# A change to a kernel

A Trainium2 kernel in Tile for eight cores. Each change is traced through the code before it is run; then its result is given, and at the end why.

## The inputs

From the reference program:

~~~python
kernel_name = 'mk_sandwich_d1_jaxref_r8_7b3f67'
_drawn_inputs = setup_float32
def setup_float32(seed: int=0):
    np.random.seed(seed)
    _w = jnp.asarray
    def _L0_attn_setup():
        import jax, jax.numpy as jnp
        import numpy as np
        B, S, D, H, HD = (2, 256, 128, 16, 64)
        key = jax.random.key(0)
        ks = jax.random.split(key, 5)
        sc = 1.0 / np.sqrt(D)
        return {'x': jax.random.normal(ks[0], (B, S, D), jnp.float32), 'Wq': jax.random.normal(ks[1], (D, H, HD), jnp.float32) * sc, 'bq': jnp.zeros((H, HD), jnp.float32), 'Wk': jax.random.normal(ks[2], (D, H, HD), jnp.float32) * sc, 'bk': jnp.zeros((H, HD), jnp.float32), 'Wv': jax.random.normal(ks[3], (D, H, HD), jnp.float32) * sc, 'bv': jnp.zeros((H, HD), jnp.float32), 'Wo': jax.random.normal(ks[4], (H, HD, D), jnp.float32) * (1.0 / np.sqrt(H * HD)), 'bo': jnp.zeros((D,), jnp.float32)}
    _L0_attn_in = _L0_attn_setup()
    def _L0_ffn_setup():
        import jax, jax.numpy as jnp
        import numpy as np
        D_MODEL, D_FF, RANK = (128, 512, 32)
        B, S = (4, 512)
        key = jax.random.key(0)
        ks = jax.random.split(key, 7)
        return {'x': jax.random.normal(ks[0], (B, S, D_MODEL), dtype=jnp.float32), 'U1': jax.random.normal(ks[1], (D_MODEL, RANK), dtype=jnp.float32) * 0.02, 'V1': jax.random.normal(ks[2], (RANK, D_FF), dtype=jnp.float32) * 0.02, 'b1': jnp.zeros((D_FF,), dtype=jnp.float32), 'U2': jax.random.normal(ks[3], (D_FF, RANK), dtype=jnp.float32) * 0.02, 'V2': jax.random.normal(ks[4], (RANK, D_MODEL), dtype=jnp.float32) * 0.02, 'b2': jnp.zeros((D_MODEL,), dtype=jnp.float32)}
    _L0_ffn_in = _L0_ffn_setup()
    _d = {'L0_attn_x': _L0_attn_in['x'], 'L0_attn_Wq': _L0_attn_in['Wq'], 'L0_attn_bq': _L0_attn_in['bq'], 'L0_attn_Wk': _L0_attn_in['Wk'], 'L0_attn_bk': _L0_attn_in['bk'], 'L0_attn_Wv': _L0_attn_in['Wv'], 'L0_attn_bv': _L0_attn_in['bv'], 'L0_attn_Wo': _L0_attn_in['Wo'], 'L0_attn_bo': _L0_attn_in['bo'], 'L0_ffn_U1': _L0_ffn_in['U1'], 'L0_ffn_V1': _L0_ffn_in['V1'], 'L0_ffn_b1': _L0_ffn_in['b1'], 'L0_ffn_U2': _L0_ffn_in['U2'], 'L0_ffn_V2': _L0_ffn_in['V2'], 'L0_ffn_b2': _L0_ffn_in['b2']}
    _x0 = _d['L0_attn_x']
    _d['L0_attn_x'] = jax.random.normal(jax.random.fold_in(jax.random.key(0), 1), (2, 2048, 128), dtype=_x0.dtype)
    del _x0
    return _d
def setup_float32(seed=0):
    import zlib
    import numpy as np
    out = dict(_drawn_inputs(seed))
    spreads = {'L0_attn_bq': (0.0, 0.269),
     'L0_attn_bk': (0.0, 0.8),
     'L0_attn_bv': (0.0, 0.1),
     'L0_attn_bo': (0.0, 0.1),
     'L0_ffn_b1': (0.0, 0.408),
     'L0_ffn_b2': (0.0, 0.1)}
    factors = {'L0_ffn_U1': 8.0, 'L0_ffn_V1': 8.0, 'L0_ffn_U2': 3.36, 'L0_ffn_V2': 2.795}
    for name, (base, spread) in spreads.items():
        noise = np.random.default_rng([zlib.crc32(name.encode()), seed]).standard_normal(out[name].shape)
        drawn = base * np.exp(spread * noise) if base else spread * noise
        out[name] = jnp.asarray(drawn.astype(out[name].dtype))
    for name, factor in factors.items():
        out[name] = (out[name] * factor).astype(out[name].dtype)
    return out
def setup_inputs():
    return {k: jnp.asarray(v).astype(jnp.bfloat16) for k, v in setup_float32(0).items()}
~~~

## The kernel

This version passes the check below.

~~~python
import concourse.bass as bass
import concourse.tile as tile
from concourse import mybir
from concourse.masks import make_identity
F32 = mybir.dt.float32
BF16 = mybir.dt.bfloat16
I32 = mybir.dt.int32
OP = mybir.AluOpType
AF = mybir.ActivationFunctionType
AX = mybir.AxisListType
EPS = 1e-5
NB, S, D, H, HD, FF = 2, 2048, 128, 16, 64, 512
QB = 512
NT = S // QB
KT = S // 128
NCH = NB * NT
NF = NCH // 2
def input_shard_spec():
    heads = ("core_a", "core_b", "hbm")
    return {
        "L0_attn_Wq": (None, heads, None),
        "L0_attn_Wk": (None, heads, None),
        "L0_attn_Wv": (None, heads, None),
        "L0_attn_bq": (heads, None),
        "L0_attn_bk": (heads, None),
        "L0_attn_bv": (heads, None),
    }
class Kernel:
    def __init__(self, tc, ins, out):
        self.tc, self.nc, self.ins, self.out = tc, tc.nc, ins, out
    def build(self):
        tc = self.tc
        with (
            tc.sbuf_pool(name="consts", bufs=1) as self.const,
            tc.sbuf_pool(name="acts", bufs=1) as self.acts,
            tc.sbuf_pool(name="work", bufs=2) as self.work,
            tc.sbuf_pool(name="small", bufs=3) as self.small,
            tc.sbuf_pool(name="pp", bufs=18) as self.pp,
            tc.sbuf_pool(name="tree", bufs=14) as self.tree,
            tc.psum_pool(name="ps_s", bufs=2) as self.ps_s,
            tc.psum_pool(name="ps_acc", bufs=1) as self.ps_acc,
            tc.psum_pool(name="ps_m", bufs=2) as self.ps_m,
        ):
            with tc.manual_schedule():
                self.attention()
    def load_x(self, eng, b, g):
        t = self.const.tile([128, 4, D], BF16, name=f"xg{b}_{g}")
        eng.dma_start(
            out=t[:], in_=self.ins["L0_attn_x"][b, g * QB : (g + 1) * QB, :].rearrange("(p n) d -> p n d", n=4)
        )
        self.xg[b, g] = t
    def load_first(self):
        nc, const, ins = self.nc, self.const, self.ins
        self.xg, self.w, self.bqk = {}, {}, {}
        def weight(eng, nm):
            wt = const.tile([128, 128], BF16, name=f"w{nm}")
            eng.dma_start(out=wt[:], in_=ins["L0_attn_W" + nm].rearrange("d h k -> d (h k)"))
            self.w[nm] = wt
        def bias(eng, nm):
            bt = const.tile([128, 1], BF16, name=f"b{nm}")
            eng.dma_start(out=bt[:], in_=ins["L0_attn_b" + nm].rearrange("h (k o) -> (h k) o", o=1))
            self.bqk[nm] = bt
        self.load_x(nc.sync, 0, 0)
        weight(nc.scalar, "k")
        weight(nc.scalar, "q")
        bias(nc.sync, "k")
        bias(nc.sync, "q")
        self.load_x(nc.scalar, 0, 1)
        self.rows = const.tile([1, 128 + 128 + 128 + 512], BF16, name="rows")
        self.bo = self.rows[:, 128:256]
        self.b2 = self.rows[:, 256:384]
        self.b1 = self.rows[:, 384:896]
        weight(nc.scalar, "v")
        self.bvb = const.tile([128, 128], BF16, name="bvb")
        nc.sync.dma_start(
            out=self.bvb[:], in_=ins["L0_attn_bv"].rearrange("(o h) k -> o (h k)", o=1).broadcast_to([128, 128])
        )
        self.load_x(nc.sync, 0, 2)
        self.load_x(nc.sync, 0, 3)
        for g in range(NT):
            self.load_x(nc.sync, 1, g)
    def first_consts(self):
        nc, const = self.nc, self.const
        self.ident = const.tile([128, 128], BF16, name="ident")
        make_identity(nc, self.ident[:])
        self.nhalf = const.tile([128, 16], F32, name="nhalf")
        nc.gpsimd.memset(self.nhalf[:], -0.5)
        self.ones = const.tile([1, 128], BF16, name="ones")
        nc.gpsimd.memset(self.ones[:], 1.0)
        self.onec = const.tile([128, 1], BF16, name="onec")
        nc.gpsimd.memset(self.onec[:], 1.0)
    def load_late(self):
        nc, const, ins = self.nc, self.const, self.ins
        q = nc.sync
        self.wo0 = const.tile([128, 8, D], BF16, name="wo0")
        q.dma_start(out=self.wo0[:], in_=ins["L0_attn_Wo"].rearrange("(r h) k m -> (h k) r m", h=2))
        q.dma_start(out=self.bo, in_=ins["L0_attn_bo"].rearrange("(o k) -> o k", o=1))
        q.dma_start(out=self.b2, in_=ins["L0_ffn_b2"].rearrange("(o k) -> o k", o=1))
        q.dma_start(out=self.b1, in_=ins["L0_ffn_b1"].rearrange("(o k) -> o k", o=1))
        self.u1 = const.tile([128, 32], BF16, name="u1")
        q.dma_start(out=self.u1[:], in_=ins["L0_ffn_U1"][:, :])
        self.v1 = const.tile([32, FF], BF16, name="v1")
        q.dma_start(out=self.v1[:], in_=ins["L0_ffn_V1"][:, :])
        self.u2 = const.tile([128, 4, 32], BF16, name="u2")
        q.dma_start(out=self.u2[:], in_=ins["L0_ffn_U2"].rearrange("(f p) r -> p f r", p=128))
        self.v20 = const.tile([32, D], BF16, name="v20")
        q.dma_start(out=self.v20[:], in_=ins["L0_ffn_V2"][:, :])
        pid = q.partition_id()
        xr = ins["L0_attn_x"].rearrange("b (t p s) d -> (b t) s p d", s=8, p=64)
        self.xo = const.tile([128, NF, D], BF16, name="xo")
        for ch in range(NCH):
            f, cc = divmod(ch, 2)
            q.dma_start(
                out=self.xo[cc * 64 : cc * 64 + 64, f, :],
                in_=xr[ch, bass.ds(pid, 1), :, :].rearrange("s p d -> (s p) d"),
            )
    UNIT = 0.93
    def grab(self):
        while self.held >= 2:
            yield
        self.held += 1
    def pe(self, cost, ready=0.0):
        while ready > self.now + 0.6 or (self.pe_left < cost and not self.pe_left == self.PE_ROOM):
            yield
        self.pe_left -= cost
        return self.now + 0.6 + (self.PE_ROOM - self.pe_left) + 0.2
    PE_ROOM = 0.45
    def dv(self, cost, ready=0.0):
        while ready > max(self.qv, self.now) + 0.15 or self.qv > self.now + 1.3:
            yield
        self.qv = max(self.qv, self.now, ready) + cost
        return self.qv + 0.1
    def po(self, cost, ready=0.0):
        while ready > max(self.qg, self.now) + 0.3 or self.qg > self.now + 2.5:
            yield
        self.qg = max(self.qg, self.now, ready) + cost
        return self.qg + 0.1
    def until(self, ready):
        while ready > self.now:
            yield
    def drop(self):
        self.held -= 1
    def mm_tile(self, shape, dtype, name):
        return self.ps_m.tile(shape, dtype, name=name, tag="m")
    def centred(self, src, shape, name):
        nc, const = self.nc, self.const
        dst = const.tile(shape, BF16, name=name)
        n = shape[1] if len(shape) == 3 else 1
        m = const.tile([shape[0], n, 1], F32, name=name + "m")
        s3 = src if len(shape) == 3 else src.unsqueeze(1)
        d3 = dst[:] if len(shape) == 3 else dst[:].unsqueeze(1)
        nc.vector.tensor_reduce(out=m[:, :, 0], in_=s3, op=OP.add, axis=AX.X)
        nc.vector.scalar_tensor_tensor(
            d3, m[:].broadcast_to([shape[0], n, D]), -1.0 / D, s3, OP.mult, OP.add
        )
        return dst
    def prep_weights(self):
        nc, const = self.nc, self.const
        yield from self.dv(2.5)
        self.wo = self.centred(self.wo0[:], [128, 8, D], "wo")
        yield
        yield from self.dv(1.8)
        self.v2 = self.centred(self.v20[:], [32, D], "v2")
        self.bo_c = self.centred(self.bo, [1, D], "boc")
        self.b2_c = self.centred(self.b2, [1, D], "b2c")
        yield from self.grab()
        t = yield from self.pe(0.4)
        ps = self.mm_tile([32, 5, 128], BF16, "pt")
        nc.tensor.transpose(ps[:, 0, :], self.u1[:], self.ident[:])
        for f in range(4):
            nc.tensor.transpose(ps[:, 1 + f, :], self.u2[:, f, :], self.ident[:])
        ut = const.tile([32, 5, 128], BF16, name="ut")
        t = yield from self.dv(0.65, t)
        nc.vector.tensor_copy(ut[:], ps[:])
        self.drop()
        yield from self.grab()
        t1 = yield from self.pe(0.3, t)
        self.w1 = const.tile([128, FF], BF16, name="w1")
        ps = self.mm_tile([128, FF], F32, "pw1")
        nc.tensor.matmul(ps[:], lhsT=ut[:, 0, :], rhs=self.v1[:], start=True, stop=True)
        yield from self.dv(0.65, t1)
        nc.vector.tensor_copy(self.w1[:], ps[:])
        self.drop()
        yield from self.grab()
        t = yield from self.pe(0.4, t)
        self.w2 = const.tile([128, 4, D], BF16, name="w2")
        ps = self.mm_tile([128, 4, D], F32, "pw2")
        for f in range(4):
            nc.tensor.matmul(ps[:, f, :], lhsT=ut[:, 1 + f, :], rhs=self.v2[:], start=True, stop=True)
        yield from self.dv(0.65, t)
        nc.vector.tensor_copy(self.w2[:], ps[:])
        self.drop()
    def norm_stats(self, srcs, parts, tag):
        nc, sm, v = self.nc, self.small, self.nc.vector
        n = len(srcs)
        st = sm.tile([128, n, 6], F32, name="st", tag="st" + tag)
        mv = sm.tile([128, n, 2], F32, name="mv", tag="mv" + tag)
        r = sm.tile([128, 2, n], F32, name="rs", tag="rs" + tag)
        for i, s in enumerate(srcs):
            v.bn_stats(st[:parts, i, :], s)
        for i in range(n):
            v.bn_aggr(mv[:parts, i, :], st[:parts, i, :])
        v.tensor_scalar(r[:parts, 0, :], mv[:parts, :, 1], EPS, None, OP.add)
        nc.gpsimd.tensor_tensor(r[:parts, 1, :], r[:parts, 0, :], self.nhalf[:parts, :n], OP.pow)
        return mv[:parts, :, 0], r[:parts, 1, :]
    def neg_shift(self, mean, r, tag):
        nb = self.small.tile([128, 4], F32, name="nb", tag="nb" + tag)
        n = mean.shape[-1]
        self.nc.vector.scalar_tensor_tensor(nb[:, :n], mean, -1.0, r, OP.mult, OP.mult)
        return nb
    def group_stats(self, b, g):
        xg = self.xg[b, g]
        self.st[b, g] = self.norm_stats([xg[:, n, :] for n in range(4)], 128, "x")
    def group_nb(self, b, g):
        self.nb[b, g] = self.neg_shift(*self.st[b, g], "x")
    def group_norm(self, b, g, eng):
        r, nb = self.st[b, g][1], self.nb[b, g]
        xn = self.work.tile([128, 4, D], BF16, name="xn", tag="xn", bufs=4)
        for n in range(4):
            eng.tensor_scalar(
                xn[:, n, :], self.xg[b, g][:, n, :], r[:, n : n + 1], nb[:, n : n + 1], OP.mult, OP.add
            )
        self.xn[b, g] = xn
    def group_T(self, b, g):
        ps = self.mm_tile([128, 4, 128], BF16, "pxT")
        for n in range(4):
            self.nc.tensor.transpose(ps[:, n, :], self.xn[b, g][:, n, :], self.ident[:])
        return ps
    def group_T_evac(self, b, g, ps):
        dst = self.xnT[b][:, g * QB : (g + 1) * QB].rearrange("d (p n) -> d n p", n=4)
        self.nc.vector.tensor_copy(dst, ps[:])
    def proj_qk(self, b, g, nm):
        ps = self.mm_tile([128, QB], F32, "pqk")
        self.nc.tensor.matmul(
            ps[:], lhsT=self.w[nm][:], rhs=self.xnT[b][:, g * QB : (g + 1) * QB], start=True, stop=True
        )
        return ps
    def proj_qk_evac(self, b, g, nm, ps, on_act=False):
        dst = (self.qT if nm == "q" else self.kT)[b, g]
        self.ready.add((nm, b, g))
        if on_act:
            self.nc.scalar.activation(dst[:], ps[:], AF.Identity, bias=self.bqk[nm][:], scale=1.0)
        else:
            self.nc.vector.tensor_scalar(dst[:], ps[:], self.bqk[nm][:], None, OP.add)
    def proj_v(self, b, g):
        nc = self.nc
        ps = self.mm_tile([128, 4, 128], F32, "pv")
        for n in range(4):
            k = g * 4 + n
            nc.tensor.matmul(
                ps[:, n, :], lhsT=self.xnT[b][:, k * 128 : (k + 1) * 128], rhs=self.w["v"][:], start=True, stop=True
            )
        return ps
    def proj_v_evac(self, b, g, ps):
        self.nc.vector.tensor_tensor(
            self.vv[b, g][:], ps[:], self.bvb[:].unsqueeze(1).broadcast_to([128, 4, 128]), OP.add
        )
        self.ready.add(("v", b, g))
    def group(self, b, g, q_too=True):
        t = 0.0
        if (b, g) not in self.st:
            t = yield from self.dv(1.35)
            self.group_stats(b, g)
            self.qg = max(self.qg, self.now, t) + 1.0
            t = self.qg + 0.1
        if (b, g) not in self.xn:
            t = yield from self.dv(0.1, t)
            self.group_nb(b, g)
            t = yield from self.po(1.7, t)
            self.group_norm(b, g, self.nc.gpsimd)
        yield from self.grab()
        t = yield from self.pe(0.35, t)
        ps = self.group_T(b, g)
        t = yield from self.dv(0.62, t)
        self.group_T_evac(b, g, ps)
        self.drop()
        yield from self.grab()
        tk = yield from self.pe(0.28, t)
        ps = self.proj_qk(b, g, "k")
        yield from self.dv(0.66, tk)
        self.proj_qk_evac(b, g, "k", ps)
        self.drop()
        yield from self.grab()
        tv = yield from self.pe(0.35, t)
        ps = self.proj_v(b, g)
        yield from self.dv(0.66, tv)
        self.proj_v_evac(b, g, ps)
        self.drop()
        if q_too:
            yield from self.group_q(b, g)
    def group_q(self, b, g):
        yield from self.grab()
        t = yield from self.pe(0.28)
        ps = self.proj_qk(b, g, "q")
        yield from self.dv(0.66, t)
        self.proj_qk_evac(b, g, "q", ps)
        self.drop()
    def qk_mm(self, s, ch, j, h, m):
        b, t = divmod(ch, NT)
        k = self.kT[b, j // 4]
        c0 = (j % 4) * 128 + 64 * m
        hs = slice(64 * h, 64 * h + 64)
        self.nc.tensor.matmul(
            s[64 * m : 64 * m + 64, h, :],
            lhsT=k[hs, c0 : c0 + 64],
            rhs=self.qT[b, t][hs, :],
            start=True,
            stop=True,
            tile_position=(64 * h, 64 * m),
        )
    def av_mm(self, acc, ch, j, p, h, m):
        v = self.vv[ch // NT, j // 4]
        ms = slice(64 * m, 64 * m + 64)
        hs = slice(64 * h, 64 * h + 64)
        self.nc.tensor.matmul(
            acc[m][hs, :],
            lhsT=v[ms, j % 4, hs],
            rhs=p[ms, h, :],
            start=(j == 0),
            stop=(j == KT - 1),
            tile_position=(64 * m, 64 * h),
        )
    def den_mm(self, den, leaves, t):
        n = len(leaves)
        for k in (2 * t, 2 * t + 1):
            for i, lf in enumerate(leaves):
                self.nc.tensor.matmul(
                    den[:, k : k + 1],
                    lhsT=lf[:, k % 2, t * 128 : t * 128 + 128],
                    rhs=self.onec[:],
                    start=i == 0,
                    stop=i == n - 1,
                )
    def scale_rows(self, den):
        nc = self.nc
        rd = self.small.tile([128, 8], BF16, name="rd", tag="rd")
        with nc.allow_low_precision("softmax denominators feed a bf16 product"):
            nc.vector.reciprocal(rd[:], den[:])
        rx = self.small.tile([128, 8, 64], BF16, name="rx", tag="rx")
        nc.vector.tensor_copy(rx[:], rd[:].unsqueeze(2).broadcast_to([128, 8, 64]))
        return rx
    def spread(self, rd):
        rb = self.mm_tile([128, 4, 128], F32, "rb")
        for t in range(4):
            self.nc.tensor.matmul(
                rb[:, t, :],
                lhsT=rd[:, 2 * t : 2 * t + 2, :].rearrange("p h c -> p (h c)"),
                rhs=self.ident[:],
                start=True,
                stop=True,
            )
        return rb
    def finish(self, ch, o, t_o):
        while len(self.leaves[ch]) < 5:
            yield
        yield from self.grab()
        den = self.mm_tile([128, 8], F32, "den")
        for t in range(4):
            e = yield from self.pe(0.32, self.leaf_at[ch])
            self.den_mm(den, self.leaves[ch], t)
        yield from self.dv(0.7, e)
        rd = self.scale_rows(den)
        self.drop()
        yield from self.grab()
        e = yield from self.pe(0.35, self.qv + 0.1)
        rb = self.spread(rd)
        e = yield from self.dv(0.65, max(e, t_o))
        ot = self.scaled(rb, o)
        self.drop()
        yield from self.po(0.1, e)
        self.exchange(ch, ot)
        if ch % 2 == 1:
            yield from self.ffn(ch // 2, e + 2.5)
    def exchange(self, ch, ot):
        f, cc = divmod(ch, 2)
        sem = self.cc.sems[ch]
        self.cc.remote_dma_broadcast_einops(
            self.recv[f][:, :, cc * 64 : cc * 64 + 64], ot[:], remote_sem=sem, rearrange="R q S c -> S q R c"
        )
        self.cc.wait_inc(sem, 16, acquire=[self.recv[f][:, :, cc * 64 : cc * 64 + 64]])
    def rows_stats(self, src, ready):
        t = yield from self.dv(0.55, ready)
        res = self.norm_stats([src], 128, "f")
        self.qg = max(self.qg, self.now, t) + 0.55
        return res, self.qg + 0.1
    def ffn(self, f, t):
        nc = self.nc
        v, g = nc.vector, nc.gpsimd
        n = 128
        recv = self.recv[f]
        yield from self.grab()
        t = yield from self.pe(0.55, t)
        y = self.mm_tile([n, D], F32, "y")
        nc.tensor.matmul(y[:], lhsT=self.ones[:, :n], rhs=self.bo_c[:], start=True, stop=False)
        for c in range(8):
            nc.tensor.matmul(y[:], lhsT=recv[:, c, :], rhs=self.wo[:, c, :], start=False, stop=(c == 7))
        (_, rs), t = yield from self.rows_stats(y[:], t)
        x1 = self.work.tile([128, D], F32, name="x1", tag="x1")
        t = yield from self.dv(0.27, t)
        v.scalar_tensor_tensor(x1[:], y[:], rs, self.xo[:, f, :], OP.mult, OP.add)
        self.drop()
        (mean, rs), t = yield from self.rows_stats(x1[:], t)
        xn = self.work.tile([128, D], BF16, name="xn2", tag="xn2")
        t = yield from self.dv(0.27, t)
        v.tensor_scalar(xn[:], x1[:], mean, rs, OP.subtract, OP.mult)
        yield from self.grab()
        t = yield from self.pe(0.1, t)
        pt = self.mm_tile([128, n], BF16, "pt2")
        nc.tensor.transpose(pt[:], xn[:], self.ident[:])
        xnT = self.work.tile([128, n], BF16, name="xn2T", tag="xn2T")
        t = yield from self.dv(0.15, t)
        v.tensor_copy(xnT[:], pt[:])
        self.drop()
        yield from self.grab()
        t = yield from self.pe(0.6, t)
        u = self.mm_tile([128, 4, n], F32, "u")
        for k in range(4):
            fs = slice(k * 128, k * 128 + 128)
            nc.tensor.matmul(u[:, k, :], lhsT=self.b1[:, fs], rhs=self.ones[:, :n], start=True, stop=False)
            nc.tensor.matmul(u[:, k, :], lhsT=self.w1[:, fs], rhs=xnT[:], start=False, stop=True)
        uh = self.work.tile([128, 4, n], F32, name="uh", tag="uh")
        t = yield from self.dv(0.62, t)
        v.tensor_scalar(uh[:], u[:], 0.5, None, OP.mult)
        self.drop()
        t = yield from self.po(3.4, t)
        z = self.work.tile([128, 4, n], F32, name="z", tag="z")
        c = 0.7978845608028654
        g.tensor_tensor(z[:], uh[:], uh[:], OP.mult)
        g.tensor_scalar(z[:], z[:], 8 * 0.044715 * c, 2 * c, OP.mult, OP.add)
        g.tensor_tensor(z[:], z[:], uh[:], OP.mult)
        yield from self.until(t)
        nc.scalar.activation(z[:], z[:], AF.Tanh)
        self.now += 0.52
        gl = self.work.tile([128, 4, n], BF16, name="gl", tag="gl")
        t = yield from self.dv(0.62, self.now + 0.1)
        v.scalar_tensor_tensor(gl[:], z[:], 1.0, uh[:], OP.add, OP.mult)
        yield from self.grab()
        t = yield from self.pe(0.35, t)
        fp = self.mm_tile([n, D], F32, "fp")
        nc.tensor.matmul(fp[:], lhsT=self.ones[:, :n], rhs=self.b2_c[:], start=True, stop=False)
        for k in range(4):
            nc.tensor.matmul(fp[:], lhsT=gl[:, k, :], rhs=self.w2[:, k, :], start=False, stop=(k == 3))
        (_, rs), t = yield from self.rows_stats(fp[:], t)
        fin = self.work.tile([128, D], BF16, name="fin", tag="fin")
        t = yield from self.dv(0.27, t)
        v.scalar_tensor_tensor(fin[:], fp[:], rs, x1[:], OP.mult, OP.add)
        self.drop()
        yield from self.po(0.1, t)
        self.gather(f, fin)
        yield from self.until(t + 3)
        self.store(f, (nc.sync, nc.sync))
    def gather(self, f, fin):
        sem = self.cc.sems[NCH + f]
        self.cc.remote_dma_broadcast_einops(self.every[f][:], fin[:], remote_sem=sem, repeat="R p f -> S p R f")
        self.cc.wait_inc(sem, 16, acquire=[self.every[f][:]])
    def store(self, f, engs):
        for i, eng in enumerate(engs):
            b, t = divmod(2 * f + i, NT)
            eng.dma_start(
                out=self.out[b, t * QB : (t + 1) * QB, :].rearrange("(p s) d -> p s d", s=8),
                in_=self.every[f][i * 64 : i * 64 + 64],
            )
    def scaled(self, rb, o):
        ot = self.work.tile([128, 8, 64], BF16, name="ot", tag="ot")
        self.nc.vector.tensor_tensor(
            ot[:].rearrange("p s c -> p c s"),
            rb[:].rearrange("p t (c s) -> p (t c) s", s=8),
            o[:].rearrange("p (c s) -> p c s", s=8),
            OP.mult,
        )
        return ot
    def heat(self, n):
        for _ in range(n):
            self.nc.tensor.matmul(self.hot, lhsT=self.warm[:, 0:128], rhs=self.warm[:], start=True, stop=True)
    def tail_den(self, leaves, first=False, last=False):
        for i, lf in enumerate(leaves):
            for k in range(8):
                t, h = divmod(k, 2)
                self.nc.tensor.matmul(
                    self.tden[:, k : k + 1],
                    lhsT=lf[:, h, t * 128 : t * 128 + 128],
                    rhs=self.onec[:],
                    start=first and i == 0 and k == 0,
                    stop=last and i == len(leaves) - 1 and k == 7,
                )
    def tail(self, acc):
        nc = self.nc
        v, g, te = nc.vector, nc.gpsimd, nc.tensor
        f, n = NF - 1, 128
        s0 = self.ps_s.tile([128, 2, QB], F32, name="s", tag="s")
        s1 = self.ps_s.tile([128, 2, QB], F32, name="s", tag="s")
        y, u = s0[:, 0, 0:128], s0[:, 1, :].rearrange("p (k n) -> p k n", k=4)
        fp, self.hot = s1[:, 0, 0:128], s1[:, 1, :]
        a0 = self.work.tile([128, QB], F32, name="a0", tag="a0")
        nc.scalar.activation(a0[:], acc[0][:], AF.Copy)
        rd = self.small.tile([128, 8], BF16, name="rd", tag="rd")
        with nc.allow_low_precision("softmax denominators feed a bf16 product"):
            v.reciprocal(rd[:], self.tden[:])
        o = self.work.tile([128, QB], F32, name="o", tag="o")
        v.tensor_tensor(o[:], acc[1][:], a0[:], OP.add)
        rx = self.small.tile([128, 8, 64], BF16, name="rx", tag="rx")
        nc.scalar.activation(rx[:], rd[:].unsqueeze(2).broadcast_to([128, 8, 64]), AF.Copy)
        nc.scalar.preload_act_table(AF.Gelu_apprx_tanh)
        te.matmul(y, lhsT=self.ones[:, :n], rhs=self.bo_c[:], start=True, stop=False)
        te.matmul(fp, lhsT=self.ones[:, :n], rhs=self.b2_c[:], start=True, stop=False)
        for k in range(4):
            te.matmul(
                u[:, k, :], lhsT=self.b1[:, k * 128 : k * 128 + 128], rhs=self.ones[:, :n], start=(k == 0), stop=False
            )
        rb = self.spread(rx)
        ot = self.scaled(rb, o)
        self.exchange(NCH - 1, ot)
        self.heat(6)
        recv = self.recv[f]
        for c in range(8):
            te.matmul(y, lhsT=recv[:, c, :], rhs=self.wo[:, c, :], start=False, stop=(c == 7))
        self.heat(4)
        _, rs = self.norm_stats([y], n, "f")
        x1 = self.work.tile([128, D], F32, name="x1", tag="x1")
        v.scalar_tensor_tensor(x1[:], y, rs, self.xo[:, f, :], OP.mult, OP.add)
        mean, rs = self.norm_stats([x1[:]], n, "f")
        xn = self.work.tile([128, D], BF16, name="xn2", tag="xn2")
        v.tensor_scalar(xn[:], x1[:], mean, rs, OP.subtract, OP.mult)
        pt = self.mm_tile([128, n], BF16, "pt2")
        te.transpose(pt[:], xn[:], self.ident[:])
        xnT = self.work.tile([128, n], BF16, name="xn2T", tag="xn2T")
        v.tensor_copy(xnT[:], pt[:])
        for k in range(4):
            te.matmul(
                u[:, k, :], lhsT=self.w1[:, k * 128 : k * 128 + 128], rhs=xnT[:], start=False, stop=(k == 3)
            )
        gl = self.work.tile([128, 4, n], BF16, name="gl", tag="gl")
        nc.scalar.activation(gl[:], u, AF.Gelu_apprx_tanh)
        for k in range(4):
            te.matmul(fp, lhsT=gl[:, k, :], rhs=self.w2[:, k, :], start=False, stop=(k == 3))
        _, rs = self.norm_stats([fp], n, "f")
        fin = self.work.tile([128, D], BF16, name="fin", tag="fin")
        v.scalar_tensor_tensor(fin[:], fp, rs, x1[:], OP.mult, OP.add)
        self.gather(f, fin)
        self.store(f, (nc.sync, nc.scalar))
    def attention(self):
        nc, tc, a = self.nc, self.tc, self.acts
        self.nb, self.st, self.xn, self.xnT, self.qT, self.kT, self.vv = {}, {}, {}, {}, {}, {}, {}
        for b in range(NB):
            self.xnT[b] = a.tile([128, S], BF16, name=f"xnT{b}")
            for g in range(NT):
                self.qT[b, g] = a.tile([128, QB], BF16, name=f"qT{b}_{g}")
                self.kT[b, g] = a.tile([128, QB], BF16, name=f"kT{b}_{g}")
                self.vv[b, g] = a.tile([128, 4, 128], BF16, name=f"v{b}_{g}")
        self.recv = [a.tile([128, 8, 128], BF16, name=f"recv{f}") for f in range(NF)]
        self.every = [a.tile([128, 8, D], BF16, name=f"every{f}") for f in range(NF)]
        self.held, self.now, self.qv, self.qg, self.pe_left = 0, 0.0, 0.0, 0.0, 0.0
        self.ready = set()
        self.load_first()
        self.first_consts()
        shared = [t[:] for t in self.recv + self.every]
        with tc.collective(replica_groups=[list(range(8))], shared_outs=shared, sems=NCH + NF) as self.cc:
            self.main_loop()
    def main_loop(self):
        nc = self.nc
        units = [(ch, j) for ch in range(NCH) for j in range(KT)]
        NU = len(units)
        self.leaves = {ch: [] for ch in range(NCH)}
        self.leaf_at = {}
        self.late = []
        warm = self.warm = self.const.tile([128, QB], BF16, name="warm")
        nc.vector.memset(warm[:], 0.0)
        wps = self.mm_tile([128, QB], F32, "warmps")
        for _ in range(10):
            nc.tensor.matmul(wps[:], lhsT=warm[:, 0:128], rhs=warm[:], start=True, stop=True)
        self.group_stats(0, 0)
        self.group_stats(0, 1)
        self.group_nb(0, 0)
        self.group_norm(0, 0, nc.vector)
        self.group_nb(0, 1)
        self.group_norm(0, 1, nc.gpsimd)
        ps = self.group_T(0, 0)
        self.group_T_evac(0, 0, ps)
        pk = self.proj_qk(0, 0, "k")
        pq = self.proj_qk(0, 0, "q")
        self.proj_qk_evac(0, 0, "k", pk)
        self.proj_qk_evac(0, 0, "q", pq, on_act=True)
        ss = {}
        for u in range(2):
            ss[u] = self.ps_s.tile([128, 2, QB], F32, name="s", tag="s")
            for h in range(2):
                for m in range(2):
                    self.qk_mm(ss[u], *units[u], h, m)
        pv = self.proj_v(0, 0)
        self.group_stats(0, 2)
        self.proj_v_evac(0, 0, pv)
        self.load_late()
        tasks = []
        starts = {}
        def at(u, gen):
            starts.setdefault(u, []).append(gen)
        at(0, self.group(0, 1, False))
        at(0, self.group(0, 2, False))
        at(2, self.group(0, 3, False))
        at(11, self.group_q(0, 1))
        at(20, self.group_q(0, 2))
        at(22, self.group_q(0, 3))
        at(28, self.prep_weights())
        for g in range(4):
            at(34 + 5 * g, self.group(1, g))
        l1q, l2q = [], []
        nodes1 = {}
        def tree_add(ch, i, p0, p1):
            t = self.tree.tile([128, 2, QB], BF16, name="t1", tag="t1")
            nc.vector.tensor_tensor(t[:], p0[:], p1[:], OP.add)
            self.qv = max(self.qv, self.now) + 0.61
            if i >= 6:
                self.leaves[ch].append(t)
                self.leaf_at[ch] = max(self.leaf_at.get(ch, 0), self.qv + 0.1)
            elif i % 2 == 0:
                nodes1[ch, i] = t
            else:
                l2q.append((self.qv + 0.1, ch, nodes1.pop((ch, i - 1)), t))
        def tree_step(force=False):
            while l1q and (self.qv < self.now + 0.8 or len(l1q) > 6 or force):
                tree_add(*l1q.pop(0))
            while l2q and ((l2q[0][0] < max(self.qg, self.now) and self.qg < self.now + 2.5) or force):
                r, ch, t0, t1 = l2q.pop(0)
                t = self.tree.tile([128, 2, QB], BF16, name="t2", tag="t2")
                nc.gpsimd.tensor_tensor(t[:], t0[:], t1[:], OP.add)
                self.qg = max(self.qg, self.now, r) + 2.1
                self.leaves[ch].append(t)
                self.leaf_at[ch] = max(self.leaf_at.get(ch, 0), self.qg + 0.1)
        acc, prev = None, None
        for u, (ch, j) in enumerate(units):
            self.u = u
            self.now += self.UNIT
            self.pe_left = self.PE_ROOM
            tasks += starts.pop(u, [])
            self.step(tasks)
            need = [("v", ch // NT, j // 4)]
            if u + 2 < NU:
                c2, j2 = units[u + 2]
                need += [("k", c2 // NT, j2 // 4), ("q", c2 // NT, c2 % NT)]
            while not self.ready.issuperset(need):
                self.late.append((u, [x for x in need if x not in self.ready]))
                self.now += 0.2
                self.pe_left = self.PE_ROOM
                self.step(tasks)
            if j == 0:
                acc = [self.ps_acc.tile([128, QB], F32, name=f"acc{m}") for m in range(2)]
            p = self.pp.tile([128, 2, QB], BF16, name="p", tag="p")
            nc.scalar.activation(p[:], ss.pop(u)[:], AF.Exp, scale=0.125)
            nxt = None
            if u + 2 < NU:
                nxt = ss[u + 2] = self.ps_s.tile([128, 2, QB], F32, name="s", tag="s")
                for h in range(2):
                    for m in range(2):
                        self.qk_mm(nxt, *units[u + 2], h, m)
            if u == NU - 1:
                tree_step(True)
                print("LATE", self.late, "left", len(tasks))
                while tasks:
                    self.now += self.UNIT
                    self.pe_left = self.PE_ROOM
                    self.step(tasks)
                self.tden = self.mm_tile([128, 8], F32, "den")
                self.tail_den(self.leaves[ch] + [prev], first=True)
            for h in range(2):
                for m in range(2):
                    self.av_mm(acc, ch, j, p, h, m)
            if ch == NCH - 1 and j >= 14:
                pass
            elif j % 2 == 1:
                l1q.append((ch, j // 2, prev, p))
            prev = p
            if j == KT - 1 and ch < NCH - 1:
                a0 = self.work.tile([128, QB], F32, name="a0", tag="a0")
                nc.vector.tensor_copy(a0[:], acc[0][:])
                o = self.work.tile([128, QB], F32, name="o", tag="o")
                nc.vector.tensor_tensor(o[:], acc[1][:], a0[:], OP.add)
                self.qv = max(self.qv, self.now + self.UNIT + 0.6) + 1.25
                tasks.append(self.finish(ch, o, self.qv + 0.1))
            tree_step()
        self.tail_den([p], last=True)
        self.tail(acc)
    def step(self, tasks):
        for gen in list(tasks):
            try:
                next(gen)
            except StopIteration:
                tasks.remove(gen)
def kernel(tc, ins, outs):
    Kernel(tc, ins, outs[0]).build()
~~~

## The check

Each version is built for the chip and then run in the instruction-level simulator with its race detector on. The run must end, and the outputs must be finite and agree with the reference within bounds. A version can fail by a data race, a semaphore race, a deadlock, NaN or inf, wrong values, a read of memory that it has not written, or a refusal by the build. The simulator fills memory that was never written with NaN and refuses most reads of bytes that still belong to an earlier tile. Tile gives a tile its slot at its first write; tiles of one tag take their slots in the order in which the code first writes them, while other ready work may be reordered; a deadlock over slots is found when the kernel is built.

## Change 1, to the kernel above

~~~diff
--- before.py
+++ after.py
@@ -97,6 +97,8 @@
         q.dma_start(out=self.bo, in_=ins["L0_attn_bo"].rearrange("(o k) -> o k", o=1))
         q.dma_start(out=self.b2, in_=ins["L0_ffn_b2"].rearrange("(o k) -> o k", o=1))
         q.dma_start(out=self.b1, in_=ins["L0_ffn_b1"].rearrange("(o k) -> o k", o=1))
+        self.b1c = const.tile([128, 4], BF16, name="b1c")
+        q.dma_start(out=self.b1c[:], in_=ins["L0_ffn_b1"].rearrange("(f p) -> p f", p=128))
         self.u1 = const.tile([128, 32], BF16, name="u1")
         q.dma_start(out=self.u1[:], in_=ins["L0_ffn_U1"][:, :])
         self.v1 = const.tile([32, FF], BF16, name="v1")
@@ -187,8 +189,10 @@
         ps = self.mm_tile([128, 4, D], F32, "pw2")
         for f in range(4):
             nc.tensor.matmul(ps[:, f, :], lhsT=ut[:, 1 + f, :], rhs=self.v2[:], start=True, stop=True)
-        yield from self.dv(0.65, t)
+        yield from self.dv(1.3, t)
         nc.vector.tensor_copy(self.w2[:], ps[:])
+        self.w2h = const.tile([128, 4, D], BF16, name="w2h")
+        nc.vector.tensor_scalar(self.w2h[:], ps[:], 0.5, None, OP.mult)
         self.drop()
     def norm_stats(self, srcs, parts, tag):
         nc, sm, v = self.nc, self.small, self.nc.vector
@@ -320,24 +324,30 @@
             stop=(j == KT - 1),
             tile_position=(64 * m, 64 * h),
         )
-    def den_mm(self, den, leaves, t):
+    def av(self, acc, ch, j, p):
+        for h in range(2):
+            for m in range(2):
+                self.av_mm(acc, ch, j, p, h, m)
+    def den_mm(self, den, leaves, k):
+        t, h = divmod(k, 2)
         n = len(leaves)
-        for k in (2 * t, 2 * t + 1):
-            for i, lf in enumerate(leaves):
-                self.nc.tensor.matmul(
-                    den[:, k : k + 1],
-                    lhsT=lf[:, k % 2, t * 128 : t * 128 + 128],
-                    rhs=self.onec[:],
-                    start=i == 0,
-                    stop=i == n - 1,
-                )
+        for i, lf in enumerate(leaves):
+            self.nc.tensor.matmul(
+                den[:, k : k + 1],
+                lhsT=lf[:, h, t * 128 : t * 128 + 128],
+                rhs=self.onec[:],
+                start=i == 0,
+                stop=i == n - 1,
+            )
     def scale_rows(self, den):
         nc = self.nc
         rd = self.small.tile([128, 8], BF16, name="rd", tag="rd")
         with nc.allow_low_precision("softmax denominators feed a bf16 product"):
             nc.vector.reciprocal(rd[:], den[:])
+        return rd
+    def widen(self, rd):
         rx = self.small.tile([128, 8, 64], BF16, name="rx", tag="rx")
-        nc.vector.tensor_copy(rx[:], rd[:].unsqueeze(2).broadcast_to([128, 8, 64]))
+        self.nc.gpsimd.tensor_copy(rx[:], rd[:].unsqueeze(2).broadcast_to([128, 8, 64]))
         return rx
     def spread(self, rd):
         rb = self.mm_tile([128, 4, 128], F32, "rb")
@@ -351,19 +361,22 @@
             )
         return rb
     def finish(self, ch, o, t_o):
-        while len(self.leaves[ch]) < 5:
+        while len(self.leaves[ch]) < 7:
             yield
         yield from self.grab()
         den = self.mm_tile([128, 8], F32, "den")
         for t in range(4):
-            e = yield from self.pe(0.32, self.leaf_at[ch])
-            self.den_mm(den, self.leaves[ch], t)
-        yield from self.dv(0.7, e)
+            for k in (2 * t, 2 * t + 1):
+                e = yield from self.pe(0.22, self.leaf_at[ch])
+                self.den_mm(den, self.leaves[ch], k)
+        e = yield from self.dv(0.12, e)
         rd = self.scale_rows(den)
         self.drop()
-        yield from self.grab()
-        e = yield from self.pe(0.35, self.qv + 0.1)
-        rb = self.spread(rd)
+        e = yield from self.po(0.5, e)
+        rx = self.widen(rd)
+        yield from self.grab()
+        e = yield from self.pe(0.35, e)
+        rb = self.spread(rx)
         e = yield from self.dv(0.65, max(e, t_o))
         ot = self.scaled(rb, o)
         self.drop()
@@ -389,11 +402,13 @@
         n = 128
         recv = self.recv[f]
         yield from self.grab()
-        t = yield from self.pe(0.55, t)
+        t = yield from self.pe(0.45, t)
         y = self.mm_tile([n, D], F32, "y")
         nc.tensor.matmul(y[:], lhsT=self.ones[:, :n], rhs=self.bo_c[:], start=True, stop=False)
         for c in range(8):
             nc.tensor.matmul(y[:], lhsT=recv[:, c, :], rhs=self.wo[:, c, :], start=False, stop=(c == 7))
+            if c == 3:
+                t = yield from self.pe(0.3)
         (_, rs), t = yield from self.rows_stats(y[:], t)
         x1 = self.work.tile([128, D], F32, name="x1", tag="x1")
         t = yield from self.dv(0.27, t)
@@ -412,21 +427,19 @@
         v.tensor_copy(xnT[:], pt[:])
         self.drop()
         yield from self.grab()
-        t = yield from self.pe(0.6, t)
         u = self.mm_tile([128, 4, n], F32, "u")
         for k in range(4):
-            fs = slice(k * 128, k * 128 + 128)
-            nc.tensor.matmul(u[:, k, :], lhsT=self.b1[:, fs], rhs=self.ones[:, :n], start=True, stop=False)
-            nc.tensor.matmul(u[:, k, :], lhsT=self.w1[:, fs], rhs=xnT[:], start=False, stop=True)
+            t1 = yield from self.pe(0.18, t)
+            nc.tensor.matmul(u[:, k, :], lhsT=self.w1[:, k * 128 : k * 128 + 128], rhs=xnT[:], start=True, stop=True)
         uh = self.work.tile([128, 4, n], F32, name="uh", tag="uh")
-        t = yield from self.dv(0.62, t)
-        v.tensor_scalar(uh[:], u[:], 0.5, None, OP.mult)
+        t = yield from self.dv(0.62, t1)
+        v.tensor_tensor(uh[:], u[:], self.b1c[:].unsqueeze(2).broadcast_to([128, 4, n]), OP.add)
         self.drop()
         t = yield from self.po(3.4, t)
         z = self.work.tile([128, 4, n], F32, name="z", tag="z")
         c = 0.7978845608028654
         g.tensor_tensor(z[:], uh[:], uh[:], OP.mult)
-        g.tensor_scalar(z[:], z[:], 8 * 0.044715 * c, 2 * c, OP.mult, OP.add)
+        g.tensor_scalar(z[:], z[:], 0.044715 * c, c, OP.mult, OP.add)
         g.tensor_tensor(z[:], z[:], uh[:], OP.mult)
         yield from self.until(t)
         nc.scalar.activation(z[:], z[:], AF.Tanh)
@@ -439,7 +452,7 @@
         fp = self.mm_tile([n, D], F32, "fp")
         nc.tensor.matmul(fp[:], lhsT=self.ones[:, :n], rhs=self.b2_c[:], start=True, stop=False)
         for k in range(4):
-            nc.tensor.matmul(fp[:], lhsT=gl[:, k, :], rhs=self.w2[:, k, :], start=False, stop=(k == 3))
+            nc.tensor.matmul(fp[:], lhsT=gl[:, k, :], rhs=self.w2h[:, k, :], start=False, stop=(k == 3))
         (_, rs), t = yield from self.rows_stats(fp[:], t)
         fin = self.work.tile([128, D], BF16, name="fin", tag="fin")
         t = yield from self.dv(0.27, t)
@@ -605,17 +618,19 @@
             at(34 + 5 * g, self.group(1, g))
         l1q, l2q = [], []
         nodes1 = {}
+        def leaf(ch, t, ready):
+            self.leaves[ch].append(t)
+            self.leaf_at[ch] = max(self.leaf_at.get(ch, 0), ready)
         def tree_add(ch, i, p0, p1):
             t = self.tree.tile([128, 2, QB], BF16, name="t1", tag="t1")
             nc.vector.tensor_tensor(t[:], p0[:], p1[:], OP.add)
             self.qv = max(self.qv, self.now) + 0.61
-            if i >= 6:
-                self.leaves[ch].append(t)
-                self.leaf_at[ch] = max(self.leaf_at.get(ch, 0), self.qv + 0.1)
-            elif i % 2 == 0:
-                nodes1[ch, i] = t
+            if i == 0:
+                nodes1[ch] = t
+            elif i == 1:
+                l2q.append((self.qv + 0.1, ch, nodes1.pop(ch), t))
             else:
-                l2q.append((self.qv + 0.1, ch, nodes1.pop((ch, i - 1)), t))
+                leaf(ch, t, self.qv + 0.1)
         def tree_step(force=False):
             while l1q and (self.qv < self.now + 0.8 or len(l1q) > 6 or force):
                 tree_add(*l1q.pop(0))
@@ -624,9 +639,8 @@
                 t = self.tree.tile([128, 2, QB], BF16, name="t2", tag="t2")
                 nc.gpsimd.tensor_tensor(t[:], t0[:], t1[:], OP.add)
                 self.qg = max(self.qg, self.now, r) + 2.1
-                self.leaves[ch].append(t)
-                self.leaf_at[ch] = max(self.leaf_at.get(ch, 0), self.qg + 0.1)
-        acc, prev = None, None
+                leaf(ch, t, self.qg + 0.1)
+        acc, prev, todo = None, None, []
         for u, (ch, j) in enumerate(units):
             self.u = u
             self.now += self.UNIT
@@ -643,6 +657,7 @@
                 self.pe_left = self.PE_ROOM
                 self.step(tasks)
             if j == 0:
+                last_acc = acc
                 acc = [self.ps_acc.tile([128, QB], F32, name=f"acc{m}") for m in range(2)]
             p = self.pp.tile([128, 2, QB], BF16, name="p", tag="p")
             nc.scalar.activation(p[:], ss.pop(u)[:], AF.Exp, scale=0.125)
@@ -653,6 +668,7 @@
                     for m in range(2):
                         self.qk_mm(nxt, *units[u + 2], h, m)
             if u == NU - 1:
+                self.av(*todo.pop(0))
                 tree_step(True)
                 print("LATE", self.late, "left", len(tasks))
                 while tasks:
@@ -661,21 +677,24 @@
                     self.step(tasks)
                 self.tden = self.mm_tile([128, 8], F32, "den")
                 self.tail_den(self.leaves[ch] + [prev], first=True)
-            for h in range(2):
-                for m in range(2):
-                    self.av_mm(acc, ch, j, p, h, m)
+            todo.append((acc, ch, j, p))
+            while len(todo) > (u < NU - 1):
+                self.av(*todo.pop(0))
             if ch == NCH - 1 and j >= 14:
                 pass
             elif j % 2 == 1:
-                l1q.append((ch, j // 2, prev, p))
+                (l2q if j // 2 in (2, 5) else l1q).append(
+                    (self.now + self.UNIT + 0.1, ch, prev, p) if j // 2 in (2, 5) else (ch, j // 2, prev, p)
+                )
             prev = p
-            if j == KT - 1 and ch < NCH - 1:
+            if j == 0 and ch > 0:
+                acc0 = last_acc
                 a0 = self.work.tile([128, QB], F32, name="a0", tag="a0")
-                nc.vector.tensor_copy(a0[:], acc[0][:])
+                nc.vector.tensor_copy(a0[:], acc0[0][:])
                 o = self.work.tile([128, QB], F32, name="o", tag="o")
-                nc.vector.tensor_tensor(o[:], acc[1][:], a0[:], OP.add)
+                nc.vector.tensor_tensor(o[:], acc0[1][:], a0[:], OP.add)
                 self.qv = max(self.qv, self.now + self.UNIT + 0.6) + 1.25
-                tasks.append(self.finish(ch, o, self.qv + 0.1))
+                tasks.append(self.finish(ch - 1, o, self.qv + 0.1))
             tree_step()
         self.tail_den([p], last=True)
         self.tail(acc)
~~~

### Trace

1. Hunks in order.
   - `load_late`: new `b1c` [128,4] BF16, loaded by a strided view of b1.
   - `prep_weights`: new `w2h` = 0.5·`ps`, read from the same PSUM tile as `w2`.
   - `av` wraps four `av_mm` calls; `den_mm` now does one column `k`.
   - `scale_rows` returns `rd`; `widen` makes `rx` on GpSimd.
   - `finish` waits for 7 leaves and yields between columns.
   - `ffn`: `y` yields after c == 3; `u` loses its bias matmul and gains yields; `uh` becomes u + b1; the constants change; `w2h` replaces `w2`.
   - Tree: pairs 0 and 1 join into one t2, pairs 2 and 5 go straight to GpSimd, and the rest are t1 leaves.
   - Main loop: `todo` delays each AV by one unit; the `acc` evacuation moves to j == 0 of the next chunk.

2. `b1c`: the view `"(f p) -> p f"` of 512 values gives [128,4] with steps 1 and 128, matching the tile. The last dim is strided, so by the Trainium skill's DMA page it lowers to one descriptor per element: 512 in all, spread over 16 engines, far below 65,535. It is slow but is described as workable. The write precedes every `ffn` read in the code. Element p of block f is b1[128f+p], which is row p of `u[:, f, :]`, because `lhsT=self.w1[:, k*128:...]` puts FF column 128k+p on partition p. The layout agrees.

3. `uh`: `tensor_tensor(uh, u, b1c.unsqueeze(2).broadcast_to([128,4,n]), OP.add)` has one PSUM input and one SBUF input, the same form as `proj_v_evac`. VectorE's limit of one PSUM tensor input is kept.

4. GELU arithmetic. Before: h = x/2; z = (8·0.044715c·h² + 2c)·h = c·x + 0.044715c·x³. After: (0.044715c·x² + c)·x, the same value. `gl` = (tanh+1)·x is now twice as large, and `w2h` is half of `w2`. In `tail`, `Gelu_apprx_tanh` yields the full GELU and still uses `self.w2`, so the scale is right on both paths. The tail's bias still comes from `self.b1`, whose load remains.

5. Is `self.w2h` set before `ffn(0)` uses it? `prep_weights` starts at unit 28 and stands ahead of `finish(1)` in `tasks`. `finish(1)` is created at unit 32, needs eight `pe(0.22)` grants at two per unit, then widen, spread, exchange and 2.5 more of modelled time. `ffn` then passes through y, two statistics, a transpose, u and tanh before `fp`. Prep's vector costs total about 6.9 µs, or about eight units. The name exists well before the read. `w2h` reads `ps` before `drop()`.

6. PSUM groups with yields inside. `den_mm` for one k runs its seven matmuls without a yield; `start` clears the bits of its own bank only, and finished columns keep their data. `u` is one start/stop matmul per k, on disjoint columns. `y` does yield in mid-accumulation: could another matmul clear its bits? Zero regions are a bank by quadrants, and `y` owns its bank until `self.drop()`; other tasks write other tiles, which never share a live bank. The sum survives.

7. Tag "m" has two slots. `u = self.mm_tile(...)` is called before the first `pe` yield, so another task may write first. Its slot comes at its first write, and `grab` limits holders to two. Between `den` and `rb`, `finish` drops and grabs again, holding nothing during `po`. The wait for leaves precedes `grab`, so it blocks nobody, and the `need` loop advances `now`. No slot cycle appears.

8. `widen`: GpSimd reads `rd` and writes `rx`, both SBUF, so its lack of PSUM access does not matter. `rx` is [128,8,64] as `spread` slices it. Tags rd and rx have three slots, with at most a couple of live `finish` tasks. `tail` builds its own `rd` and `rx`.

9. Leaf count. Pairs 0 and 1 give one t2; pairs 2 and 5 give two t2; pairs 3, 4, 6 and 7 give four t1. The sum is 7, matching `< 7`. In the last chunk pair 7 is skipped, leaving six leaves plus `prev` (j = 14) and `p` (j = 15): all 16 tiles are counted once. `nodes1[ch]` is set at i = 0 and popped at i = 1, in `l1q` order.

10. AV delay, by hand. u=0: `todo` has one entry and nothing pops. u=1: AV(0,0). u=16: `last_acc` = old, `acc` = new; `todo` holds (old,0,15),(new,1,0); AV(0,15) pops, then `a0` and `o` read `acc0`, the old pair. u=17: AV(1,0) is the first write of the new pair, after the old readers in the code. With bufs=1 the release therefore precedes the reuse. u=127: the explicit pop emits AV of 126; then one entry is appended and `len(todo) > 0` drains it. `tail(acc)` sees all 16 keys. `finish(ch - 1, …)` covers chunks 0 to 6.

11. Slots of `p`: 18. Can direct GpSimd pairs hold `p` too long? Pair 2 of chunk 2 uses p of u=36 and 37, and u=36's slot is wanted at u=54 at the earliest. Pool load there is groups at about 2.7 each, from units 34, 39, 44 and 49 (10.8 in total), plus roughly 5 for finish and `ffn(0)`. From u=37 to 54 there are about 16 µs; two t2 adds need 4.2 and their gate `qg < now + 2.5` opens whenever the backlog falls. Even with tasks taking precedence, the estimated lag is below 16 units. Pair 5 (u=42, wanted at 60 at the earliest) has the lighter period after unit 52. The delayed AV adds only one unit. The margin is estimated, not exact.

12. Tree slots: t1 takes six per chunk and t2 three, against 14 each; the leaves are freed within the next chunk. That is over two chunks of room. The space added is about 1 KiB per partition.

13. Exchange order: in `finish`, `exchange` follows `widen`, `spread` and `scaled` in the code, and `ffn`'s recv reads follow both exchanges. Semaphores are still one per chunk, and the `wait_inc` lines are unchanged.

14. Forecast: no certain fault is found. The riskiest new access is the first write of the new `acc` at AV(ch,0), closed by the one-entry `todo`, which emits it a unit after `nc.vector.tensor_tensor(o[:], acc0[1][:], a0[:], OP.add)`. Residual doubts are the element-strided `b1c` load and the `p` slot lag. The version should pass.

Verdict before the run: it passes the check (chance of passing: 87 in 100).

### Result

The version deadlocked.

~~~text
concourse.bass_interp.DeadlockException: Deadlock detected!
Tile o_1901 (needed by I-1902, InstTensorTensor from kernel.py::695) is waiting for a slot of tag 'o' (without tag= or offset=, a tile's tag is its name) of pool 'work' (bufs=2); all of that tag's slots are held by o_1235, o_1553.
Tile acc1_1887 (needed by I-1930, InstMatmult from kernel.py::319) is waiting for a slot of tag 'acc1' (without tag= or offset=, a tile's tag is its name) of pool 'ps_acc' (bufs=1); all of that tag's slots are held by acc1_1539.
If the tiles on a line above must be live at the same time, raise bufs= for their tag or give some of them another tag.
Core 0, ins I-1931, InstMatmult from kernel.py::319 deadlocked waiting for instruction I-1930, InstMatmult from kernel.py::319 to start in instruction I-1931
Core 0, ins I-1932, InstMatmult from kernel.py::319 deadlocked waiting for instruction I-1931, InstMatmult from kernel.py::319 to start in instruction I-1932
Core 0, ins I-1934, InstTensorTensor from kernel.py::478 deadlocked waiting for instruction I-1902, InstTensorTensor from kernel.py::695 to start in instruction I-1934
Core 0, ins I-1935, InstRemoteDMABroadcastHostgenTriggerAnt from kernel.py::390 deadlocked waiting for instruction I-1934, InstTensorTensor from kernel.py::478 to complete in instruction I-1935
Core 0, ins I-1936, InstRemoteWaitInc from kernel.py::393 deadlocked waiting for instruction I-1935, InstRemoteDMABroadcastHostgenTriggerAnt from kernel.py::390 to complete in instruction I-1936
Core 0, ins I-1937, InstMatmult from kernel.py::335 deadlocked waiting for instruction I-1932, InstMatmult from kernel.py::319 to start in instruction I-1937
Core 0, ins I-1938, InstMatmult from kernel.py::335 deadlocked waiting for instruction I-1937, InstMatmult from kernel.py::335 to start in instruction I-1938
Core 0, ins I-1939, InstMatmult from kernel.py::335 deadlocked waiting for instruction I-1938, InstMatmult from kernel.py::335 to start in instruction I-1939
[cut]
~~~

## Trying a fix

The scaling product I-1934, which feeds `exchange`, stands behind I-1902 on VectorE. I-1902 first writes o_1901, while o_1235 and o_1553 hold both slots. I-1934 is likely the last reader of o_1235, so its slot frees only behind the write that wants it. I-1930 waits for acc1_1539, which I-1902 reads. `finish` therefore lasted over 32 units. `finish` now needs seven leaves; before the last unit, `l1q` drains only when `self.qv < self.now + 0.8` or above six entries. Change 1 sends it six pairs a chunk, not eight, so the last pairs can wait sixteen units. Then come eight column grants and another `grab`, likely contested by the groups. A repair must let three `o` tiles live: a third slot keeps the change's schedule. Both `o` sites get the same count. The message is cut.

~~~diff
--- before.py
+++ after.py
@@ -510,5 +510,5 @@
         with nc.allow_low_precision("softmax denominators feed a bf16 product"):
             v.reciprocal(rd[:], self.tden[:])
-        o = self.work.tile([128, QB], F32, name="o", tag="o")
+        o = self.work.tile([128, QB], F32, name="o", tag="o", bufs=3)
         v.tensor_tensor(o[:], acc[1][:], a0[:], OP.add)
         rx = self.small.tile([128, 8, 64], BF16, name="rx", tag="rx")
@@ -692,5 +692,5 @@
                 a0 = self.work.tile([128, QB], F32, name="a0", tag="a0")
                 nc.vector.tensor_copy(a0[:], acc0[0][:])
-                o = self.work.tile([128, QB], F32, name="o", tag="o")
+                o = self.work.tile([128, QB], F32, name="o", tag="o", bufs=3)
                 nc.vector.tensor_tensor(o[:], acc0[1][:], a0[:], OP.add)
                 self.qv = max(self.qv, self.now + self.UNIT + 0.6) + 1.25
~~~

The third `o` can be written while two older ones await `scaled`; the fourth comes sixteen units later, whereas I-1934 follows I-1902 by about two. The emission order is unchanged. One more slot adds 2 KiB per partition to roughly 195 KiB, below about 208. Tags t1, p and rx have room by count. A later pile-up on another tag, hidden so far, or a wrong value is the remaining risk, judged modest. Chance of passing: 80 in 100.

The patched version passed the check.

The run confirms that a third `o` slot lets this schedule be built and gives right values; not run on a chip. It does not prove why `finish` was late. The patch cures the fault, adds no order, and gives up 2 KiB per partition. "A repair must let three `o` tiles live" is too strict: issuing `scaled` before the third `o` would also do, and lowering `len(l1q) > 6` is a step towards that. "Tags t1, p and rx have room by count" is false for `p`: pairs sent straight to `l2q` wait on modelled times, without a length threshold. The count does not assure `t1` either: three chunks write eighteen `t1` tiles into fourteen slots, and the leaves among them are held until `den_mm`.

## Why change 1 failed

The rule comes from the code: with two slots, `scaled` for chunk c must be issued before the third `o`, at u = 16c+48. Before the change, eight pushes per chunk forced pair 7 out by 16c+27, against a third `o` at 16c+47. With six pushes the bound is 16c+31, which leaves seventeen units instead of twenty, and the new `finish` has more steps to fit in. A third slot moves the limit to 16c+64; no line bounds the delay itself.

On a chip. The build stops while the instructions are being ordered, so no program exists and nothing reaches a chip.

The trace in hindsight. No step counted tag `o`. Step 7 wrote "The wait for leaves precedes `grab`, so it blocks nobody"; that wait holds an `o` slot across it. Step 8 assumed "at most a couple of live `finish` tasks" without a latest unit for the first one's `scaled`. Step 10 followed `acc0` into `o` and stopped. Step 14 called the new `acc` access closed by the one-entry `todo`; that order puts the AV behind the write of `o`, and nothing in it frees a slot for that write.

Step 9 showed that seven leaves arrive, not when. The printed `len(l1q) > 6`, six pushes per chunk and `work` with `bufs=2` gave the dates 16c+31 and 16c+48 before the run. Step 11 estimated lag for `p` only and looked only at Pool, leaving out the `l1q` backlog. Step 12's "freed within the next chunk" is not assured either: if pair 7 is forced only at 16c+31, `den_mm` reads the leaves in chunk c+2.

To carry over. When a change alters how many entries feed a queue drained by a length threshold, recompute the latest unit at which the last entry leaves. Compare that plus the consumer's remaining steps with the unit that writes the tile which needs a slot back, for every tag the waiting generator holds.
